# A change to a kernel

A Trainium2 kernel in raw Bass. Each change is traced through the code before it is run; then its result is given, and at the end why.

## The inputs

From the reference program:

~~~python
kernel_name = 'mk_adj_ffn_d1_adj_256_57b0e8'
~~~

The reference program's inputs, by name, type and shape:

~~~text
x: float32 [128, 128, 256]
adj: float32 [128, 128, 128]
L0_gnn_W: float32 [256, 256]
L0_gnn_a: float32 [512, 1]
L0_ffn_Wr: float32 [256, 8]
L0_ffn_br: float32 [8]
L0_ffn_W1: float32 [8, 256, 256]
L0_ffn_b1: float32 [8, 256]
L0_ffn_g1: float32 [8, 256]
L0_ffn_be1: float32 [8, 256]
L0_ffn_m1: float32 [8, 256]
L0_ffn_v1: float32 [8, 256]
L0_ffn_W2: float32 [8, 256, 256]
L0_ffn_b2: float32 [8, 256]
L0_ffn_g2: float32 [8, 256]
L0_ffn_be2: float32 [8, 256]
L0_ffn_m2: float32 [8, 256]
L0_ffn_v2: float32 [8, 256]
L0_ffn_Wo: float32 [8, 256, 256]
L0_ffn_bo: float32 [8, 256]
~~~

## The kernel

This version passes the check below. Parts that the changes do not touch are left out, as marked.

~~~python
from contextlib import ExitStack
import concourse.bass as bass
from concourse import mybir
F32 = mybir.dt.float32
F32R = mybir.dt.float32r
ALU = mybir.AluOpType
ACT = mybir.ActivationFunctionType
AX_X = mybir.AxisListType.X
P = 128
LN_EPS = 1e-5
ADJ_EPS = 1e-6
BN_EPS = 1e-3
SLOPE = 0.2
def wait(eng, sem, value):
    if isinstance(value, int) and value <= 0:
        return
    eng.wait_ge(sem, value)
def adj_ffn(nc, x, adj, gnn_w, gnn_a, wr, br, w1, b1, g1, be1, m1, v1, w2, b2, g2, be2, m2, v2, wo, bo, out):
    B, N, D = x.shape
    E = wr.shape[1]
    C = D // P
# ... lines 22 to 27 stand in the diff
    x_g = x.rearrange("(g b) n d -> g n b d", b=GB)
    adj_g = adj.rearrange("(g b) i j -> g i b j", b=GB)
    out_g = out.rearrange("(g b) n d -> g n b d", b=GB)
    x1_dram = nc.dram_tensor("x1_scratch", (G, P, GB * D), F32, kind="Internal").ap()
    with ExitStack() as ctx:
        def sb(name, shape, dt=F32, stack=ctx):
            return stack.enter_context(nc.sbuf_tensor(name, shape, dt))
        def sem(name, stack=ctx):
            return stack.enter_context(nc.semaphore(name))
        ident = sb("ident", [P, P])
        minus_half = sb("minus_half", [P, 2 * EC])
        eps_cols = sb("eps_cols", [P, GB])
        minus_one = sb("minus_one", [P, GB])
        w_hi = sb("w_hi", [P, NW, C, D], F32R)
# ... lines 42 to 47 stand in the diff
        setup_done = sem("setup_done")
        phase_a_done = sem("phase_a_done")
        with ExitStack() as sa:
            def sba(name, shape, dt=F32):
                return sb(name, shape, dt, sa)
            def ps(name, shape):
                return sa.enter_context(nc.psum_tensor(name, shape, F32))
            w_stage = [sba(f"w_stage{i}", [P, C, D]) for i in range(2)]
            bn_rows = sba("bn_rows", [EC, 2, 5, P])
            bn_in = sba("bn_in", [P, 2, 5, EC])
# ... lines 58 to 66 stand in the diff
            st1 = sba("st1", [P, GB, 6])
            mv1 = [sba(f"mv1_{i}", [P, GB, 2]) for i in range(2)]
            ve1 = sba("ve1", [P, GB])
            neg_mean1 = sba("neg_mean1", [P, GB])
            nb1 = [sba(f"nb1_{i}", [P, GB]) for i in range(2)]
# ... lines 72 to 103 stand in the diff
            w_slots_free = sem("w_slots_free", sa)
            small_loaded = sem("small_loaded", sa)
# ... lines 106 to 111 left out
            bnst1 = sem("bnst1", sa)
# ... lines 113 to 115 left out
            nb1_done = sem("nb1_done", sa)
            xn_done = sem("xn_done", sa)
            xT_ready = sem("xT_ready", sa)
# ... lines 119 to 126 stand in the diff
            neg_m_done = sem("neg_m_done", sa)
            bias_done = sem("bias_done", sa)
            e_max_done = sem("e_max_done", sa)
            e_done = sem("e_done", sa)
            p_done = sem("p_done", sa)
            pT_ready = sem("pT_ready", sa)
            pT_copied = sem("pT_copied", sa)
            h_ready = sem("h_ready", sa)
            rowsum_done = sem("rowsum_done", sa)
            rinv_done = sem("rinv_done", sa)
            x1_done = sem("x1_done", sa)
            x1_stored = [sem(f"x1_stored{i}", sa) for i in range(2)]
            bnst2 = sem("bnst2", sa)
            stats2_done = sem("stats2_done", sa)
# ... lines 141 to 148 stand in the diff
            w_dram = [w.rearrange("e (c p) n -> e p c n", p=P) for w in (w1, w2, wo)]
            def num(g):
                return 2 * g[0] + g[1]
            def ago(g, n):
                q = g[1] - n
                return (g[0] + q // 2, q % 2)
            def exists(g):
                return not isinstance(g[0], int) or 0 <= num(g) < G
            def over_groups(eng, step):
# ... lines 158 to 162 left out
                for i in range(2 * K1, G + 4):
                    step((i // 2, i % 2))
            def matrix(g):
                i = num(g) - 2 * K0
                return i if not isinstance(i, int) or 0 <= i < NW else None
            block = sa.enter_context(nc.Block())
            @block.sync
            def _(sp):
                def load_x(g):
                    p = g[1]
                    wait(sp, xn_done, num(g) - 1)
# ... lines 174 to 180 stand in the diff
                sp.dma_start(bo_sb[:, :], bo).then_inc(small_loaded, 16)
                for layer, rows in enumerate(((g1, b1, be1, m1, v1), (g2, b2, be2, m2, v2))):
                    for i, r in enumerate(rows):
                        sp.dma_start(bn_rows[:, layer, i, :],
                                     r.rearrange("e (c p) -> (e c) p", p=P)).then_inc(small_loaded, 16)
                def step(g, layer=None):
                    p = g[1]
                    if exists(ago(g, -2)):
                        load_x(ago(g, -2))
                    if layer is not None:
                        i = matrix(g)
                        sp.wait_ge(w_slots_free, i + 1)
                        sp.dma_start(w_stage[p][:, :, :], w_dram[layer][i - layer * E]).then_inc(w_loaded[p], 16)
                    if exists(g):
                        wait(sp, p_done, num(g) - 1)
                        sp.dma_start(adj_sb[p][:, :, :], adj_g[num(g)]).then_inc(adj_loaded[p], 16)
                    r = ago(g, 1)
# ... lines 198 to 204 stand in the diff
                                     ).then_inc(x1_stored[b[1]], 16)
                for i in range(2 * K0):
                    step((i // 2, i % 2))
                for layer in range(3):
                    with sp.Fori(K0 + layer * E // 2, K0 + (layer + 1) * E // 2) as k:
                        step((k, 0), layer)
                        step((k, 1), layer)
                for i in range(2 * K1, G + 4):
                    step((i // 2, i % 2))
                for p in range(2):
                    sp.wait_ge(x1_stored[p], 16 * (G // 2))
            @block.gpsimd
            def _(pool):
                nc.gpsimd.memset(ident[:, :], 0.0).then_inc(bn_step, 1)
                nc.gpsimd.memset(minus_half[:, :], -0.5).then_inc(w_slots_free, 2)
# ... lines 220 to 225 stand in the diff
                pool.wait_ge(setup_done, 1)
                def rstd_1(g):
                    p = g[1]
                    pool.wait_ge(stats1_done, num(g) + 1)
                    wait(pool, nb1_done, num(g))
                    nc.gpsimd.tensor_tensor(ve1[:, :], mv1[p][:, :, 1], eps_cols[:, :], ALU.add)
                    nc.gpsimd.tensor_tensor(neg_mean1[:, :], mv1[p][:, :, 0], minus_one[:, :],
                                            ALU.mult).then_inc(ve1_done, 1)
# ... lines 234 to 237 left out
                    nc.gpsimd.tensor_tensor(nb1[p][:, :], neg_mean1[:, :], rstd1[p][:, :],
                                            ALU.mult).then_inc(nb1_done, 1)
                pool.wait_ge(setup_copied, 4)
                exps = minus_half[:, :].rearrange("p (l n) -> p l n", l=2)
                scale = bn_cols[:, 0:4:2, :]
                shift = bn_cols[:, 1:4:2, :]
                nc.gpsimd.tensor_scalar(bn_tmp[:, 0], bn_in[:, :, 4, :], BN_EPS, None, ALU.add).then_inc(bn_step, 1)
                nc.gpsimd.tensor_tensor(bn_tmp[:, 2], bn_in[:, :, 1, :], bn_in[:, :, 3, :],
                                        ALU.subtract).then_inc(bn_step, 1)
# ... lines 247 to 249 left out
                nc.gpsimd.tensor_tensor(scale, bn_in[:, :, 0, :], bn_tmp[:, 1], ALU.mult).then_inc(bn_step, 1)
                pool.wait_ge(bn_step, 5)
                nc.gpsimd.tensor_tensor(bn_tmp[:, 3], bn_tmp[:, 2], scale, ALU.mult).then_inc(bn_step, 1)
# ... lines 253 to 266 stand in the diff
                        pool.wait_ge(ve2_done, num(t) + 1)
# ... lines 268 to 279 stand in the diff
                        nc.gpsimd.tensor_tensor(w_lo[:, i, :, :], w_stage[g[1]][:, :, :],
                                                w_hi[:, i, :, :].bitcast(F32), ALU.subtract).then_inc(w_slots_free, 1)
                over_groups(pool, step)
            @block.scalar
            def _(act):
                act.wait_ge(setup_T, 1)
                nc.scalar.activation(gwT[:, :, :], ps_h[:, 0:C, :], ACT.Copy).then_inc(setup_copied, 1)
                nc.scalar.activation(a_cols[:, :], ps_s[:, 0, 0:2 * C], ACT.Copy).then_inc(setup_copied, 1)
# ... lines 288 to 294 stand in the diff
                    act.wait_ge(nb1_done, num(g) + 1)
                    wait(act, xT_ready, num(g))
                    for b4 in range(GB):
                        last = nc.scalar.activation(xn[:, b4, :], x_sb[p][:, b4, :], ACT.Identity,
                                                    bias=nb1[p][:, b4:b4 + 1], scale=rstd1[p][:, b4:b4 + 1])
                    last.then_inc(xn_done, 1)
                def step(g):
                    p = g[1]
                    b = ago(g, 2)
                    if exists(b):
# ... lines 305 to 342 stand in the diff
                def stats_1(g):
                    wait(dve, stats1_done, num(g))
                    dve.wait_ge(x_loaded[g[1]], 16 * (g[0] + 1))
                    for b4 in range(GB):
                        last = nc.vector.bn_stats(st1[:, b4, :], x_sb[g[1]][:, b4, :])
                    last.then_inc(bnst1, 1)
                def aggregate_1(g):
                    for b4 in range(GB):
                        last = nc.vector.bn_aggr(mv1[g[1]][:, b4, :], st1[:, b4, :])
                    last.then_inc(stats1_done, 1)
                def aggregate_2(g):
                    for b4 in range(GB):
                        last = nc.vector.bn_aggr(mv2[g[1]][:, b4, :], st2[:, b4, :])
# ... lines 356 to 382 stand in the diff
                        wait(dve, pT_ready, num(a))
                        nc.vector.scalar_tensor_tensor(out=p_sb[:, :, :], in0=adj_sb[r][:, :, :], scalar=ADJ_EPS,
# ... lines 385 to 431 stand in the diff
                pe.wait_ge(setup_done, 1)
                pe.wait_ge(small_loaded, 16 * N_SMALL)
                for m in range(C):
                    for c in range(C):
                        nc.tensor.transpose(ps_h[:, m, c * P:(c + 1) * P], gw[:, c, m * P:(m + 1) * P], ident[:, :])
                for r in range(10):
                    nc.tensor.transpose(ps_bn[:, r, :], bn_rows[:, r // 5, r % 5, :], ident[0:EC, 0:EC])
                nc.tensor.transpose(ps_s[:, 0, 0:2 * C], a_rows[:, :], ident[0:2 * C, 0:2 * C]).then_inc(setup_T, 1)
                pe.wait_ge(setup_copied, 2)
                a_pair = a_cols[:, :].rearrange("p (k m) -> p m k", k=2)
                for c in range(C):
                    for m in range(C):
                        last = nc.tensor.matmul(ps_s[:, 1, 2 * c:2 * c + 2], gwT[:, m, c * P:(c + 1) * P],
# ... lines 445 to 506 stand in the diff
            neg_max = sbb("neg_max", [P, 1])
            e_w = sbb("e_w", [P, E])
            e_sum = sbb("e_sum", [P, 1])
            e_rinv = sbb("e_rinv", [P, 1])
            w_node = sbb("w_node", [P, E])
            w_nodeT = sbb("w_nodeT", [E, P])
            w_bc = sbb("w_bc", [P, E, P])
            bias_out = sbb("bias_out", [P, D])
            x1t = sbb("x1t", [P, GB, D])
            st = sbb("st", [P, GB, 6])
            mv = sbb("mv", [P, GB, 2])
            ve = sbb("ve", [P, GB])
            rstd = sbb("rstd", [P, GB])
            xnb = sbb("xnb", [P, GB, D])
            xT_hi = sbb("xT_hi", [P, C, T], F32R)
            xT_lo = sbb("xT_lo", [P, C, T], F32R)
            h1 = sbb("h1", [P, C, T])
            h1_hi = [sbb(f"h1_hi{i}", [P, C, T], F32R) for i in range(2)]
            h1_lo = [sbb(f"h1_lo{i}", [P, C, T], F32R) for i in range(2)]
            h2 = sbb("h2", [P, C, T])
            h2w = sbb("h2w", [P, C, T])
            h2_hi = [sbb(f"h2_hi{i}", [P, C, T], F32R) for i in range(2)]
            h2_lo = [sbb(f"h2_lo{i}", [P, C, T], F32R) for i in range(2)]
            yT = sbb("yT", [P, C, T])
            resb = sbb("resb", [P, GB, D])
            out_sb = sbb("out_sb", [P, GB, D])
            ps_l1 = psb("ps_l1", [P, C, T])
            ps_l2 = psb("ps_l2", [P, C, T])
            ps_y = psb("ps_y", [P, C, T])
            ps_t = psb("ps_t", [P, GB * D])
# ... lines 537 to 540 left out
            router = semb("router")
# ... lines 542 to 549 left out
            xT_ready = semb("xTb_ready")
# ... lines 551 to 586 left out
            def _(sp):
                def load_x1(t):
                    wait(sp, xnb_done, t)
                    sp.dma_start(x1t[:, :, :].rearrange("p b d -> p (b d)"), x1_dram[t]).then_inc(x1_loaded, 16)
                def first():
                    load_x1(0)
                def body(t, last):
                    if not last:
                        load_x1(t + 1)
                    wait(sp, out_done, t)
                    sp.dma_start(resb[:, :, :].rearrange("p b d -> p (b d)"), x1_dram[t]).then_inc(res_loaded_b, 16)
                    sp.wait_ge(out_done, t + 1)
                    sp.dma_start(out_g[t], out_sb[:, :, :]).then_inc(out_stored, 16)
                over_tiles(sp, first, body)
                sp.wait_ge(out_stored, 16 * G)
            @block.gpsimd
            def _(pool):
                def norm(t):
                    pool.wait_ge(stats_done, t + 1)
                    nc.gpsimd.tensor_tensor(ve[:, :], mv[:, :, 1], eps_cols[:, :], ALU.add).then_inc(ve_done, 1)
# ... lines 607 to 611 left out
                def body(t, last):
# ... lines 613 to 615 left out
                    nc.gpsimd.tensor_tensor(resb[:, :, :], resb[:, :, :],
                                            bias_out[:, None, :].to_broadcast([P, GB, D]),
                                            ALU.add).then_inc(resb_done, 1)
                over_tiles(pool, first, body)
            @block.scalar
            def _(act):
                def relu(u, psum, ready, h, done, row):
                    e = u[1]
                    for c in range(C):
                        act.wait_ge(ready, 2 * uno(u) + c + 1)
                        last = nc.scalar.activation(h[:, c, :], psum[:, c, :], ACT.Relu,
                                                    bias=bn_cols[:, row + 1, C * e + c:C * e + c + 1],
                                                    scale=bn_cols[:, row, C * e + c:C * e + c + 1])
                    last.then_inc(done, 1)
                def layer_1(u):
# ... lines 631 to 634 left out
                    nc.scalar.activation(h1_hi[u[1] % 2][:, :, :], h1[:, :, :], ACT.Copy).then_inc(hi1_done, 1)
                def layer_2(u):
# ... lines 637 to 640 left out
                    nc.scalar.activation(h2_hi[u[1] % 2][:, :, :], h2w[:, :, :], ACT.Copy).then_inc(hi2_done, 1)
                def x_high(t):
                    act.wait_ge(xT_ready, t + 1)
                    wait(act, l1_done, 2 * E * t)
                    nc.scalar.activation(xT_hi[:, :, :], ps_t_x, ACT.Copy).then_inc(xhi_done, 1)
                def y_copy(t):
                    act.wait_ge(l3_done, E * (t + 1))
                    wait(act, yT_ready, t)
                    nc.scalar.activation(yT[:, :, :], ps_y[:, :, :], ACT.Copy).then_inc(y_copied, 1)
                def first():
# ... lines 651 to 657 stand in the diff
                                         ACT.Copy).then_inc(router_act, 1)
                    nc.scalar.activation(w_nodeT[:, :], ps_y[0:E, 0, 0:P], ACT.Copy).then_inc(router_act, 1)
                    act.wait_ge(router_pe, 4)
                    nc.scalar.activation(bias_out[:, :], ps_y[:, 1, 0:D], ACT.Copy).then_inc(router_act, 2)
# ... lines 662 to 679 left out
            def _(dve):
# ... lines 681 to 689 left out
                def normalise(t):
                    dve.wait_ge(rstd_done, t + 1)
                    dve.wait_ge(stats_done, t + 1)
                    for b4 in range(GB):
                        last = nc.vector.tensor_scalar(xnb[:, b4, :], x1t[:, b4, :], mv[:, b4, 0:1],
                                                       rstd[:, b4:b4 + 1], ALU.subtract, ALU.mult)
                    last.then_inc(xnb_done, 1)
                def x_low(t):
                    dve.wait_ge(xhi_done, t + 1)
                    nc.vector.tensor_tensor(xT_lo[:, :, :], ps_t_x, xT_hi[:, :, :].bitcast(F32),
                                            ALU.subtract).then_inc(xlo_done, 1)
                def layer_1(u):
                    dve.wait_ge(hi1_done, uno(u) + 1)
                    p = u[1] % 2
                    nc.vector.tensor_tensor(h1_lo[p][:, :, :], h1[:, :, :], h1_hi[p][:, :, :].bitcast(F32),
                                            ALU.subtract).then_inc(lo1_done, 1)
                def layer_2(u):
# ... lines 707 to 709 left out
                    nc.vector.tensor_tensor(h2w[:, :, :].rearrange("p c (b n) -> p (c b) n", n=N),
                                            h2[:, :, :].rearrange("p c (b n) -> p (c b) n", n=N),
                                            w_bc[:, e:e + 1, :].to_broadcast([P, C * GB, N]),
                                            ALU.mult).then_inc(m2_done, 1)
                    dve.wait_ge(hi2_done, uno(u) + 1)
                    nc.vector.tensor_tensor(h2_lo[p][:, :, :], h2w[:, :, :], h2_hi[p][:, :, :].bitcast(F32),
                                            ALU.subtract).then_inc(lo2_done, 1)
                def out_add(t):
# ... lines 718 to 720 left out
                    nc.vector.tensor_tensor(out_sb[:, :, :], ps_t_y, resb[:, :, :], ALU.add).then_inc(out_done, 1)
                def first():
# ... lines 723 to 740 stand in the diff
                    layer_1((0, 0))
                    layer_1((0, 1))
# ... lines 743 to 763 left out
            def _(pe):
                def product(acc_ps, i, src_hi, src_lo, m, start, stop):
                    cols = slice(m * P, (m + 1) * P)
                    terms = [(w, s, c) for c in range(C) for w, s in ((w_hi, src_hi), (w_hi, src_lo), (w_lo, src_hi))]
                    for n, (w, s, c) in enumerate(terms):
                        mm = nc.tensor.matmul(acc_ps, w[:, i, c, cols], s[:, c, :], start=start and n == 0,
# ... lines 770 to 784 left out
                def layer_3(u):
# ... lines 786 to 789 left out
                    for m in range(C):
                        mm = product(ps_y[:, m, :], 2 * E + e, h2_hi[e % 2], h2_lo[e % 2], m, e == 0, e == E - 1)
                    mm.then_inc(l3_done, 1)
                def x_transpose(t):
                    pe.wait_ge(xnb_done, t + 1)
                    wait(pe, out_done, t - 1)
                    for c in range(C):
                        for b4 in range(GB):
                            last = nc.tensor.transpose(ps_t_x[:, c, b4 * N:(b4 + 1) * N],
                                                       xnb[:, b4, c * P:(c + 1) * P], ident[:, :])
                    last.then_inc(xT_ready, 1)
                def y_transpose(t):
                    pe.wait_ge(y_copied, t + 1)
                    pe.wait_ge(xlo_done, t + 2 if not (isinstance(t, int) and t == G - 1) else G)
                    for b4 in range(GB):
                        for m in range(C):
                            last = nc.tensor.transpose(ps_t_y[:, b4, m * P:(m + 1) * P],
# ... lines 807 to 813 stand in the diff
                    last.then_inc(router_pe, 1)
                    x_transpose(0)
                    pe.wait_ge(router_act, 1)
                    for c in range(C):
# ... lines 818 to 824 stand in the diff
                                         start=True, stop=True)
                    nc.tensor.transpose(ps_y[0:E, 0, 0:P], w_node[:, :], ident[:, :]).then_inc(router_pe, 1)
                    pe.wait_ge(router_act, 4)
                    nc.tensor.matmul(ps_y[:, 1, 0:D], w_nodeT[:, :], bo_sb[:, :], start=True,
# ... lines 829 to 865 left out
~~~

## The check

Each version is built for the chip and then run in the instruction-level simulator with its race detector on. The run must end, and the outputs must be finite and agree with the reference within bounds. A version can fail by a data race, a semaphore race, a deadlock, NaN or inf, wrong values, a read of memory that it has not written, or a refusal by the build. The simulator fills memory that was never written with NaN and refuses most reads of bytes that still belong to an earlier tile. The race detector takes semaphore waits and drains, with what follows from them, as order. Queue order serves between TensorE's matmuls and transposes, except in the row-tile case below; on another engine it does not order a compute instruction's write after an earlier compute instruction's read, whatever the distance. It also counts as data races, when nothing orders them, two engines on one PSUM bank and 32-partition quadrant, reads included; two matmuls from different row tiles of one tiling mode into one bank and quadrant; and two Pool instructions in which different Q7 cores both read or both write the same 16 partitions, the cores being counted from each operand's start partition. A wait on an engine's compute instruction covers its earlier compute instructions. Most reads of SBUF or PSUM bytes last written under another tensor's name are refused, padding included.

## Change 1, to the kernel above

~~~diff
--- before.py
+++ after.py
@@ -22,6 +22,7 @@
     GB = 4
     T = GB * N
     G = B // GB
+    HB = GB // 2
     EC = E * C
     NW = 3 * E
     assert N == P and T == 512 and G % 2 == 0
@@ -42,6 +43,7 @@
         w_lo = sb("w_lo", [P, NW, C, D], F32R)
         bn_cols = sb("bn_cols", [P, 4, EC])
         acc = sb("acc", [P, GB, D])
+        nb_acc = sb("nb_acc", [P, GB])
         wr_sb = sb("wr_sb", [P, C, E])
         br_sb = sb("br_sb", [P, E])
         bo_sb = sb("bo_sb", [E, D])
@@ -58,9 +60,8 @@
             bn_tmp = sba("bn_tmp", [P, 4, 2, EC])
             a_rows = sba("a_rows", [2 * C, P])
             a_cols = sba("a_cols", [P, 2 * C])
-            gw = sba("gw", [P, C, D])
+            gw = sba("gw", [P, C, D + 2])
             gwT = sba("gwT", [P, C, D])
-            va = sba("va", [P, C, 2])
             x_sb = [sba(f"x_sb{i}", [P, GB, D]) for i in range(2)]
             res = [sba(f"res{i}", [P, GB, D]) for i in range(2)]
             adj_sb = [sba(f"adj_sb{i}", [P, GB, N]) for i in range(2)]
@@ -72,32 +73,32 @@
             rstd1 = [sba(f"rstd1_{i}", [P, GB]) for i in range(2)]
             xn = sba("xn", [P, GB, D])
             xnT = sba("xnT", [P, C, T])
-            wh = [sba(f"wh{i}", [P, GB, D]) for i in range(2)]
-            s_sb = [sba(f"s_sb{i}", [P, GB, 2]) for i in range(2)]
+            wh = [sba(f"wh{i}", [P, GB, D + 2]) for i in range(2)]
             s2max = sba("s2max", [P, GB])
             neg_u = sba("neg_u", [P, GB])
             neg_m = sba("neg_m", [P, GB])
             exp_bias = [sba(f"exp_bias{i}", [P, 2, GB]) for i in range(2)]
-            e_sb = [sba(f"e_sb{i}", [P, 2, GB, N]) for i in range(2)]
+            e_sb = sba("e_sb", [P, 2, GB, N])
             e_max = sba("e_max", [P, GB, N])
             p_sb = sba("p_sb", [P, GB, N])
             pT = sba("pT", [P, GB, N])
             rowsum = sba("rowsum", [P, GB])
-            rinv = [sba(f"rinv{i}", [P, GB]) for i in range(2)]
+            rinv = sba("rinv", [P, GB])
             x1 = [sba(f"x1_{i}", [P, GB, D]) for i in range(2)]
             st2 = sba("st2", [P, GB, 6])
             mv2 = [sba(f"mv2_{i}", [P, GB, 2]) for i in range(2)]
             ve2 = sba("ve2", [P, GB])
             neg_mean2 = sba("neg_mean2", [P, GB])
             rstd2 = [sba(f"rstd2_{i}", [P, GB]) for i in range(2)]
-            nb2 = [sba(f"nb2_{i}", [P, GB]) for i in range(2)]
-            xn2 = [sba(f"xn2_{i}", [P, GB, D]) for i in range(2)]
-            ps_xT = ps("ps_xT", [P, C, T])
-            ps_wh = ps("ps_wh", [P, GB, D])
+            x1s_low = sba("x1s_low", [P, HB, D])
+            x1s_high = sba("x1s_high", [P, HB, D])
+            nb2 = sba("nb2", [P, GB])
+            ps_th = ps("ps_th", [P, GB * D])
+            ps_xT = ps_th[:, :].rearrange("p (c t) -> p c t", c=C)
+            ps_h = ps_th[:, :].rearrange("p (b d) -> p b d", b=GB)
+            ps_wh = ps("ps_wh", [P, GB, T])
             ps_pT = ps("ps_pT", [P, GB, N])
-            ps_h = ps("ps_h", [P, GB, D])
             ps_s = ps("ps_s", [P, GB, N])
-            ps_cols = ps_s[:, 0, 0:2 * GB].rearrange("p (b k) -> p b k", k=2)
             ps_bn = ps_pT[:, :, :].rearrange("p b n -> p (b n)")[:, 0:10 * EC].rearrange("p (r k) -> p r k", k=EC)
             w_loaded = [sem(f"w_loaded{i}", sa) for i in range(2)]
             w_hi_done = sem("w_hi_done", sa)
@@ -119,8 +120,6 @@
             xT_copied = sem("xT_copied", sa)
             wh_ready = sem("wh_ready", sa)
             wh_copied = sem("wh_copied", sa)
-            s_ready = sem("s_ready", sa)
-            s_copied = sem("s_copied", sa)
             s2b_ready = sem("s2b_ready", sa)
             s2max_done = sem("s2max_done", sa)
             neg_u_done = sem("neg_u_done", sa)
@@ -141,8 +140,10 @@
             ve2_done = sem("ve2_done", sa)
             rstd2_done = sem("rstd2_done", sa)
             nb2_done = sem("nb2_done", sa)
-            xn2_done = sem("xn2_done", sa)
-            acc_done = sem("acc_done", sa)
+            x1s_low_done = sem("x1s_low_done", sa)
+            x1s_high_done = sem("x1s_high_done", sa)
+            acc_low_done = sem("acc_low_done", sa)
+            acc_high_done = sem("acc_high_done", sa)
             N_SMALL = 10 + 5
             K0, K1 = 3, G // 2 - 1
             assert 2 * (K1 - K0) == NW and E % 2 == 0
@@ -174,7 +175,7 @@
                     sp.dma_start(x_sb[p][:, :, :], x_g[num(g)]).then_inc(x_loaded[p], 16)
                 load_x((0, 0))
                 load_x((0, 1))
-                sp.dma_start(gw[:, :, :], gnn_w.rearrange("(c p) n -> p c n", p=P)).then_inc(small_loaded, 16)
+                sp.dma_start(gw[:, :, 0:D], gnn_w.rearrange("(c p) n -> p c n", p=P)).then_inc(small_loaded, 16)
                 sp.dma_start(a_rows[:, :], gnn_a.rearrange("(r p) o -> r (p o)", p=P)).then_inc(small_loaded, 16)
                 sp.dma_start(wr_sb[:, :, :], wr.rearrange("(c p) e -> p c e", p=P)).then_inc(small_loaded, 16)
                 sp.dma_start(br_sb[:, :], br.partition_broadcast(P)).then_inc(small_loaded, 16)
@@ -198,7 +199,7 @@
                     if exists(r):
                         wait(sp, x1_done, num(r) - 1)
                         sp.dma_start(res[r[1]][:, :, :], x_g[num(r)]).then_inc(res_loaded[r[1]], 16)
-                    b = ago(g, 3)
+                    b = ago(g, 2)
                     if exists(b):
                         wait(sp, x1_done, num(b) + 1)
                         sp.dma_start(x1_dram[num(b)], x1[b[1]][:, :, :].rearrange("p b d -> p (b d)")
@@ -220,6 +221,7 @@
                 nc.gpsimd.memset(eps_cols[:, :], LN_EPS)
                 nc.gpsimd.memset(minus_one[:, :], -1.0)
                 nc.gpsimd.memset(acc[:, :, :], 0.0)
+                nc.gpsimd.memset(nb_acc[:, :], 0.0)
                 pool.wait_ge(bn_step, 1)
                 nc.gpsimd.affine_select(out=ident[:, :], in_=ident[:, :], compare_op=ALU.not_equal, fill=1.0,
                                         base=0, pattern=[[-1, P]], channel_multiplier=1).then_inc(setup_done, 1)
@@ -253,14 +255,20 @@
                 pool.wait_ge(bn_step, 6)
                 nc.gpsimd.tensor_tensor(shift, bn_tmp[:, 3], bn_in[:, :, 2, :], ALU.add)
                 def step(g):
-                    nxt = ago(g, -1)
+                    nxt = ago(g, -2)
                     if exists(nxt):
                         rstd_1(nxt)
-                    t = ago(g, 4)
+                    h = ago(g, 4)
+                    if exists(h):
+                        pool.wait_ge(x1s_low_done, num(h) + 1)
+                        wait(pool, acc_low_done, num(h))
+                        nc.gpsimd.tensor_tensor(acc[:, :HB, :], acc[:, :HB, :], x1s_low[:, :, :],
+                                                ALU.add).then_inc(acc_low_done, 1)
+                    t = ago(g, 3)
                     if exists(t):
                         p = t[1]
                         pool.wait_ge(stats2_done, num(t) + 1)
-                        wait(pool, nb2_done, num(t))
+                        wait(pool, acc_high_done, num(t))
                         nc.gpsimd.tensor_tensor(ve2[:, :], mv2[p][:, :, 1], eps_cols[:, :], ALU.add)
                         nc.gpsimd.tensor_tensor(neg_mean2[:, :], mv2[p][:, :, 0], minus_one[:, :],
                                                 ALU.mult).then_inc(ve2_done, 1)
@@ -268,12 +276,17 @@
                         nc.gpsimd.tensor_tensor(rstd2[p][:, :], ve2[:, :], minus_half[:, 0:GB],
                                                 ALU.pow).then_inc(rstd2_done, 1)
                         pool.wait_ge(rstd2_done, num(t) + 1)
-                        nc.gpsimd.tensor_tensor(nb2[p][:, :], neg_mean2[:, :], rstd2[p][:, :],
+                        nc.gpsimd.tensor_tensor(nb2[:, :], neg_mean2[:, :], rstd2[p][:, :],
                                                 ALU.mult).then_inc(nb2_done, 1)
-                        pool.wait_ge(xn2_done, num(t) + 1)
-                        wait(pool, acc_done, num(t))
-                        nc.gpsimd.tensor_tensor(acc[:, :, :], acc[:, :, :], xn2[t[1]][:, :, :],
-                                                ALU.add).then_inc(acc_done, 1)
+                        wait(pool, acc_high_done, num(t))
+                        nc.gpsimd.tensor_tensor(x1s_high[:, :, :], x1[p][:, HB:, :],
+                                                rstd2[p][:, HB:, None].to_broadcast([P, HB, D]),
+                                                ALU.mult).then_inc(x1s_high_done, 1)
+                        pool.wait_ge(nb2_done, num(t) + 1)
+                        nc.gpsimd.tensor_tensor(nb_acc[:, :], nb_acc[:, :], nb2[:, :], ALU.add)
+                        pool.wait_ge(x1s_high_done, num(t) + 1)
+                        nc.gpsimd.tensor_tensor(acc[:, HB:, :], acc[:, HB:, :], x1s_high[:, :, :],
+                                                ALU.add).then_inc(acc_high_done, 1)
                     i = matrix(g)
                     if i is not None:
                         pool.wait_ge(w_hi_done, i + 1)
@@ -288,7 +301,7 @@
                 nc.scalar.activation(bn_in[:, :, :, :].rearrange("p l i k -> p (l i) k"), ps_bn,
                                      ACT.Copy).then_inc(setup_copied, 1)
                 act.wait_ge(setup_T, 2)
-                nc.scalar.activation(va[:, :, :], ps_s[:, 1, 0:2 * C].rearrange("p (c k) -> p c k", k=2),
+                nc.scalar.activation(gw[:, :, D:D + 2], ps_s[:, 1, 0:2 * C].rearrange("p (c k) -> p c k", k=2),
                                      ACT.Copy).then_inc(setup_copied, 1)
                 def normalise(g):
                     p = g[1]
@@ -305,38 +318,40 @@
                         act.wait_ge(pT_ready, num(b) + 1)
                         wait(act, h_ready, num(b))
                         nc.scalar.activation(pT[:, :, :], ps_pT[:, :, :], ACT.Copy).then_inc(pT_copied, 1)
+                    t = ago(g, 4)
+                    if exists(t):
+                        act.wait_ge(rstd2_done, num(t) + 1)
+                        wait(act, acc_low_done, num(t))
+                        for b4 in range(HB):
+                            last = nc.scalar.activation(x1s_low[:, b4, :], x1[t[1]][:, b4, :], ACT.Copy,
+                                                        scale=rstd2[t[1]][:, b4:b4 + 1])
+                        last.then_inc(x1s_low_done, 1)
                     nxt = ago(g, -1)
                     if exists(nxt):
                         normalise(nxt)
-                    t = ago(g, 4)
-                    if exists(t):
-                        act.wait_ge(nb2_done, num(t) + 1)
-                        wait(act, acc_done, num(t) - 1)
+                    a = ago(g, 1)
+                    if exists(a):
+                        r = a[1]
+                        act.wait_ge(bias_done, num(a) + 1)
+                        wait(act, e_max_done, num(a))
                         for b4 in range(GB):
-                            last = nc.scalar.activation(xn2[t[1]][:, b4, :], x1[t[1]][:, b4, :], ACT.Identity,
-                                                        bias=nb2[t[1]][:, b4:b4 + 1], scale=rstd2[t[1]][:, b4:b4 + 1])
-                        last.then_inc(xn2_done, 1)
-                    if exists(g):
-                        act.wait_ge(bias_done, num(g) + 1)
-                        wait(act, p_done, num(g) - 1)
-                        for b4 in range(GB):
-                            nc.scalar.activation(e_sb[p][:, 0, b4, :], ps_s[:, b4, :], ACT.Exp,
-                                                 bias=exp_bias[p][:, 0, b4:b4 + 1])
-                            last = nc.scalar.activation(e_sb[p][:, 1, b4, :], ps_s[:, b4, :], ACT.Exp,
-                                                        bias=exp_bias[p][:, 1, b4:b4 + 1], scale=SLOPE)
+                            nc.scalar.activation(e_sb[:, 0, b4, :], ps_s[:, b4, :], ACT.Exp,
+                                                 bias=exp_bias[r][:, 0, b4:b4 + 1])
+                            last = nc.scalar.activation(e_sb[:, 1, b4, :], ps_s[:, b4, :], ACT.Exp,
+                                                        bias=exp_bias[r][:, 1, b4:b4 + 1], scale=SLOPE)
                         last.then_inc(e_done, 1)
-                    if exists(nxt):
-                        act.wait_ge(xT_ready, num(nxt) + 1)
-                        wait(act, wh_ready, num(nxt))
-                        nc.scalar.activation(xnT[:, :, :], ps_xT[:, :, :], ACT.Copy).then_inc(xT_copied, 1)
-                    if exists(g):
-                        act.wait_ge(wh_ready, num(g) + 1)
-                        wait(act, h_ready, num(g) - 1)
-                        nc.scalar.activation(wh[p][:, :, :], ps_wh[:, :, :], ACT.Copy).then_inc(wh_copied, 1)
                     i = matrix(g)
                     if i is not None:
                         act.wait_ge(w_loaded[p], 16 * (g[0] - K0 + 1))
                         nc.scalar.activation(w_hi[:, i, :, :], w_stage[p][:, :, :], ACT.Copy).then_inc(w_hi_done, 1)
+                    if exists(g):
+                        act.wait_ge(wh_ready, num(g) + 1)
+                        wait(act, h_ready, num(g) - 1)
+                        nc.scalar.activation(wh[p][:, :, :], ps_wh[:, :, 0:D + 2], ACT.Copy).then_inc(wh_copied, 1)
+                    if exists(nxt):
+                        act.wait_ge(xT_ready, num(nxt) + 1)
+                        wait(act, wh_ready, num(nxt))
+                        nc.scalar.activation(xnT[:, :, :], ps_xT, ACT.Copy).then_inc(xT_copied, 1)
                 over_groups(act, step)
             @block.vector
             def _(dve):
@@ -356,27 +371,59 @@
                     last.then_inc(stats2_done, 1)
                 def step(g):
                     p = g[1]
-                    b = ago(g, 3)
+                    a = ago(g, 1)
+                    r = a[1]
+                    if exists(a):
+                        dve.wait_ge(s2b_ready, num(a) + 1)
+                        nc.vector.tensor_reduce(s2max[:, :], ps_s[:, :, :], AX_X, ALU.max).then_inc(s2max_done, 1)
+                        dve.wait_ge(s2max_done, num(a) + 1)
+                        nc.vector.scalar_tensor_tensor(out=neg_u[:, :], in0=s2max[:, :], scalar=-1.0,
+                                                       in1=wh[r][:, :, D], op0=ALU.mult,
+                                                       op1=ALU.subtract).then_inc(neg_u_done, 1)
+                        dve.wait_ge(neg_u_done, num(a) + 1)
+                        nc.vector.scalar_tensor_tensor(out=neg_m[:, :], in0=neg_u[:, :], scalar=SLOPE,
+                                                       in1=neg_u[:, :], op0=ALU.mult,
+                                                       op1=ALU.min).then_inc(neg_m_done, 1)
+                        dve.wait_ge(neg_m_done, num(a) + 1)
+                        wait(dve, e_done, num(a) - 1)
+                        nc.vector.tensor_tensor(exp_bias[r][:, 0, :], wh[r][:, :, D], neg_m[:, :], ALU.add)
+                        nc.vector.scalar_tensor_tensor(out=exp_bias[r][:, 1, :], in0=wh[r][:, :, D], scalar=SLOPE,
+                                                       in1=neg_m[:, :], op0=ALU.mult,
+                                                       op1=ALU.add).then_inc(bias_done, 1)
+                    nxt = ago(g, -2)
+                    if exists(nxt):
+                        stats_1(nxt)
+                    b = ago(g, 2)
                     q = b[1]
+                    t = ago(g, 3)
+                    if exists(nxt):
+                        dve.wait_ge(bnst1, num(nxt) + 1)
+                        wait(dve, nb1_done, num(nxt) - 1)
+                    if exists(t):
+                        dve.wait_ge(bnst2, num(t) + 1)
+                        wait(dve, nb2_done, num(t) - 1)
+                    if exists(b):
+                        dve.wait_ge(rowsum_done, num(b) + 1)
+                        nc.vector.reciprocal(rinv[:, :], rowsum[:, :]).then_inc(rinv_done, 1)
+                    if exists(nxt):
+                        aggregate_1(nxt)
+                    if exists(t):
+                        aggregate_2(t)
                     if exists(b):
                         dve.wait_ge(h_ready, num(b) + 1)
                         dve.wait_ge(rinv_done, num(b) + 1)
                         dve.wait_ge(res_loaded[q], 16 * (b[0] + 1))
                         wait(dve, x1_stored[q], 16 * b[0])
-                        wait(dve, xn2_done, num(b) - 1)
+                        wait(dve, x1s_low_done, num(b) - 1)
+                        wait(dve, x1s_high_done, num(b) - 1)
                         for b4 in range(GB):
                             last = nc.vector.scalar_tensor_tensor(out=x1[q][:, b4, :], in0=ps_h[:, b4, :],
-                                                                  scalar=rinv[q][:, b4:b4 + 1], in1=res[q][:, b4, :],
+                                                                  scalar=rinv[:, b4:b4 + 1], in1=res[q][:, b4, :],
                                                                   op0=ALU.mult, op1=ALU.add)
                         last.then_inc(x1_done, 1)
-                    if exists(g):
-                        dve.wait_ge(s_ready, num(g) + 1)
-                        nc.vector.tensor_copy(s_sb[p][:, :, :], ps_cols).then_inc(s_copied, 1)
-                    a = ago(g, 1)
-                    r = a[1]
                     if exists(a):
                         dve.wait_ge(e_done, num(a) + 1)
-                        nc.vector.tensor_tensor(e_max[:, :, :], e_sb[r][:, 0, :, :], e_sb[r][:, 1, :, :],
+                        nc.vector.tensor_tensor(e_max[:, :, :], e_sb[:, 0, :, :], e_sb[:, 1, :, :],
                                                 ALU.max).then_inc(e_max_done, 1)
                         dve.wait_ge(e_max_done, num(a) + 1)
                         dve.wait_ge(adj_loaded[r], 16 * (a[0] + 1))
@@ -385,47 +432,14 @@
                                                        in1=e_max[:, :, :], op0=ALU.add,
                                                        op1=ALU.mult).then_inc(p_done, 1)
                         dve.wait_ge(p_done, num(a) + 1)
+                        wait(dve, rinv_done, num(a))
                         nc.vector.tensor_reduce(rowsum[:, :], p_sb[:, :, :], AX_X, ALU.add).then_inc(rowsum_done, 1)
-                    if exists(g):
-                        dve.wait_ge(s2b_ready, num(g) + 1)
-                        nc.vector.tensor_reduce(s2max[:, :], ps_s[:, :, :], AX_X, ALU.max).then_inc(s2max_done, 1)
-                        dve.wait_ge(s2max_done, num(g) + 1)
-                        dve.wait_ge(s_copied, num(g) + 1)
-                        nc.vector.scalar_tensor_tensor(out=neg_u[:, :], in0=s2max[:, :], scalar=-1.0,
-                                                       in1=s_sb[p][:, :, 0], op0=ALU.mult,
-                                                       op1=ALU.subtract).then_inc(neg_u_done, 1)
-                        dve.wait_ge(neg_u_done, num(g) + 1)
-                        nc.vector.scalar_tensor_tensor(out=neg_m[:, :], in0=neg_u[:, :], scalar=SLOPE,
-                                                       in1=neg_u[:, :], op0=ALU.mult,
-                                                       op1=ALU.min).then_inc(neg_m_done, 1)
-                        dve.wait_ge(neg_m_done, num(g) + 1)
-                        wait(dve, e_done, num(g) - 1)
-                        nc.vector.tensor_tensor(exp_bias[p][:, 0, :], s_sb[p][:, :, 0], neg_m[:, :], ALU.add)
-                        nc.vector.scalar_tensor_tensor(out=exp_bias[p][:, 1, :], in0=s_sb[p][:, :, 0], scalar=SLOPE,
-                                                       in1=neg_m[:, :], op0=ALU.mult,
-                                                       op1=ALU.add).then_inc(bias_done, 1)
-                    nxt = ago(g, -2)
-                    if exists(nxt):
-                        stats_1(nxt)
                     if exists(b):
                         wait(dve, stats2_done, num(b))
                         dve.wait_ge(x1_done, num(b) + 1)
                         for b4 in range(GB):
                             last = nc.vector.bn_stats(st2[:, b4, :], x1[q][:, b4, :])
                         last.then_inc(bnst2, 1)
-                    if exists(nxt):
-                        dve.wait_ge(bnst1, num(nxt) + 1)
-                        wait(dve, nb1_done, num(nxt) - 1)
-                    if exists(b):
-                        dve.wait_ge(bnst2, num(b) + 1)
-                        wait(dve, nb2_done, num(b) - 1)
-                    if exists(a):
-                        dve.wait_ge(rowsum_done, num(a) + 1)
-                        nc.vector.reciprocal(rinv[r][:, :], rowsum[:, :]).then_inc(rinv_done, 1)
-                    if exists(nxt):
-                        aggregate_1(nxt)
-                    if exists(b):
-                        aggregate_2(b)
                 over_groups(dve, step)
             @block.tensor
             def _(pe):
@@ -445,62 +459,62 @@
                                                 a_pair[:, m, :], start=(m == 0), stop=(m == C - 1))
                 last.then_inc(setup_T, 1)
                 pe.wait_ge(setup_copied, 4)
+                def project(g, graphs):
+                    for b4 in graphs:
+                        for c in range(C):
+                            mm = nc.tensor.matmul(ps_wh[:, b4, 0:D + 2], xnT[:, c, b4 * N:(b4 + 1) * N],
+                                                  gw[:, c, :], start=(c == 0), stop=(c == C - 1))
+                    return mm
                 def step(g):
-                    p = g[1]
+                    a = ago(g, 1)
                     b = ago(g, 2)
-                    q = b[1]
+                    nxt = ago(g, -1)
                     if exists(b):
                         pe.wait_ge(p_done, num(b) + 1)
                         wait(pe, pT_copied, num(b))
                         for b4 in range(GB):
                             last = nc.tensor.transpose(ps_pT[:, b4, :], p_sb[:, b4, :], ident[:, :])
                         last.then_inc(pT_ready, 1)
+                    if exists(a):
+                        pe.wait_ge(wh_copied, num(a) + 1)
+                        wait(pe, e_done, num(a))
+                        wait(pe, s2max_done, num(a))
+                        for b4 in range(GB):
+                            last = nc.tensor.matmul(ps_s[:, b4, :], wh[a[1]][:, b4, D + 1:D + 2].to_broadcast([P, P]),
+                                                    ident[:, :], start=True, stop=True)
+                        last.then_inc(s2b_ready, 1)
                     if exists(g):
                         pe.wait_ge(xT_copied, num(g) + 1)
-                        wait(pe, e_done, num(g))
-                        wait(pe, s2max_done, num(g))
+                        wait(pe, wh_copied, num(g))
+                        project(g, range(GB // 2))
+                    if exists(b):
+                        pe.wait_ge(pT_copied, num(b) + 1)
+                        pe.wait_ge(wh_copied, num(b) + 1)
+                        wait(pe, x1_done, num(b))
+                        pe.wait_ge(xT_copied, min(num(g) + 1, G) if isinstance(g[0], int) else num(g) + 1)
                         for b4 in range(GB):
-                            for c in range(C):
-                                last = nc.tensor.matmul(ps_cols[:, b4, :], xnT[:, c, b4 * N:(b4 + 1) * N],
-                                                        va[:, c, :], start=(c == 0), stop=(c == C - 1))
-                        last.then_inc(s_ready, 1)
-                        wait(pe, wh_copied, num(g))
-                        def project(graphs):
-                            for b4 in graphs:
-                                for c in range(C):
-                                    mm = nc.tensor.matmul(ps_wh[:, b4, :], xnT[:, c, b4 * N:(b4 + 1) * N],
-                                                          gw[:, c, :], start=(c == 0), stop=(c == C - 1))
-                            return mm
-                        project(range(GB // 2))
-                        pe.wait_ge(s_copied, num(g) + 1)
-                        for b4 in range(GB):
-                            last = nc.tensor.matmul(ps_s[:, b4, :], s_sb[p][:, b4, 1:2].to_broadcast([P, P]),
-                                                    ident[:, :], start=True, stop=True)
-                        last.then_inc(s2b_ready, 1)
-                        project(range(GB // 2, GB)).then_inc(wh_ready, 1)
-                    nxt = ago(g, -1)
+                            last = nc.tensor.matmul(ps_h[:, b4, :], pT[:, b4, :], wh[b[1]][:, b4, 0:D], start=True,
+                                                    stop=True)
+                        last.then_inc(h_ready, 1)
+                    if exists(g):
+                        project(g, range(GB // 2, GB)).then_inc(wh_ready, 1)
                     if exists(nxt):
                         pe.wait_ge(xn_done, num(nxt) + 1)
                         wait(pe, xT_copied, num(nxt))
+                        wait(pe, x1_done, num(b) + 1)
                         for c in range(C):
                             for b4 in range(GB):
                                 last = nc.tensor.transpose(ps_xT[:, c, b4 * N:(b4 + 1) * N],
                                                            xn[:, b4, c * P:(c + 1) * P], ident[:, :])
                         last.then_inc(xT_ready, 1)
-                    if exists(b):
-                        pe.wait_ge(pT_copied, num(b) + 1)
-                        pe.wait_ge(wh_copied, num(b) + 1)
-                        wait(pe, x1_done, num(b))
-                        for b4 in range(GB):
-                            last = nc.tensor.matmul(ps_h[:, b4, :], pT[:, b4, :], wh[q][:, b4, :], start=True,
-                                                    stop=True)
-                        last.then_inc(h_ready, 1)
                 over_groups(pe, step)
         with ExitStack() as sbk:
             def sbb(name, shape, dt=F32):
                 return sb(name, shape, dt, sbk)
             def psb(name, shape):
                 return sbk.enter_context(nc.psum_tensor(name, shape, F32))
+            feat_sum = sbb("feat_sum", [P, D])
+            nb_sum = sbb("nb_sum", [P, 1])
             feat = sbb("feat", [P, D])
             featT = sbb("featT", [P, C, P])
             logits = sbb("logits", [P, E])
@@ -651,7 +665,7 @@
                     act.wait_ge(router_pe, 1)
                     nc.scalar.activation(featT[:, :, :], ps_l1[:, 0, 0:D].rearrange("p (c n) -> p c n", c=C),
                                          ACT.Copy, scale=1.0 / B).then_inc(router_act, 1)
-                    act.wait_ge(router, 4)
+                    act.wait_ge(router, 5)
                     nc.scalar.activation(e_w[:, :], logits[:, :], ACT.Exp, bias=neg_max[:, :]).then_inc(router_act, 1)
                     act.wait_ge(router_pe, 3)
                     nc.scalar.activation(w_bc[:, :, :], ps_l2[:, :, :].rearrange("p c (e n) -> p (c e) n", n=P),
@@ -723,18 +737,22 @@
                     norm(0)
                     dve.wait_ge(bnst, 1)
                     aggregate(0)
-                    nc.vector.tensor_reduce(feat[:, :], acc[:, :, :].rearrange("p b d -> p d b"), AX_X,
+                    nc.vector.tensor_reduce(nb_sum[:, :], nb_acc[:, :], AX_X, ALU.add)
+                    nc.vector.tensor_reduce(feat_sum[:, :], acc[:, :, :].rearrange("p b d -> p d b"), AX_X,
+                                            ALU.add).then_inc(router, 1)
+                    dve.wait_ge(router, 1)
+                    nc.vector.tensor_scalar(feat[:, :], feat_sum[:, :], nb_sum[:, :], None,
                                             ALU.add).then_inc(router, 1)
                     normalise(0)
                     dve.wait_ge(router_pe, 2)
                     nc.vector.tensor_tensor(logits[:, :], ps_l1[:, 1, 0:E], br_sb[:, :], ALU.add).then_inc(router, 1)
-                    dve.wait_ge(router, 2)
+                    dve.wait_ge(router, 3)
                     nc.vector.tensor_reduce(neg_max[:, :], logits[:, :], AX_X, ALU.max, negate=True).then_inc(router, 2)
                     dve.wait_ge(router_act, 2)
                     nc.vector.reduce_sum(e_sum[:, :], e_w[:, :], AX_X).then_inc(router, 1)
-                    dve.wait_ge(router, 5)
+                    dve.wait_ge(router, 6)
                     nc.vector.reciprocal(e_rinv[:, :], e_sum[:, :]).then_inc(router, 1)
-                    dve.wait_ge(router, 6)
+                    dve.wait_ge(router, 7)
                     nc.vector.tensor_scalar(w_node[:, :], e_w[:, :], e_rinv[:, :], None, ALU.mult).then_inc(router, 1)
                     dve.wait_ge(router_act, 4)
                     x_low(0)
@@ -807,7 +825,7 @@
                                                        yT[:, m, b4 * N:(b4 + 1) * N], ident[:, :])
                     last.then_inc(yT_ready, 1)
                 def first():
-                    pe.wait_ge(router, 1)
+                    pe.wait_ge(router, 2)
                     for c in range(C):
                         last = nc.tensor.transpose(ps_l1[:, 0, c * P:(c + 1) * P], feat[:, c * P:(c + 1) * P],
                                                    ident[:, :])
@@ -818,7 +836,7 @@
                         last = nc.tensor.matmul(ps_l1[:, 1, 0:E], featT[:, c, :], wr_sb[:, c, :],
                                                 start=(c == 0), stop=(c == C - 1))
                     last.then_inc(router_pe, 1)
-                    pe.wait_ge(router, 7)
+                    pe.wait_ge(router, 8)
                     w_out = ps_l2[:, :, :].rearrange("p c (e n) -> p (c e) n", n=P)
                     for e in range(E):
                         nc.tensor.matmul(w_out[:, e, :], w_node[:, e:e + 1].to_broadcast([P, P]), ident[:, :],
~~~

### Trace

1. Hunks in order.
   - HB = 2. A persistent nb_acc is added.
   - gw and wh widen to D+2 columns. va and s_sb go.
   - e_sb, rinv and nb2 become single. xn2 gives way to x1s_low and x1s_high.
   - PSUM: ps_th is shared by ps_xT and ps_h, and ps_wh is [P, 4, 512].
   - Semaphores: s_ready, s_copied, xn2_done and acc_done leave; x1s_low/high_done and acc_low/high_done enter.
   - SP: the gw load is narrower, and the x1 store moves from g-3 to g-2.
   - Pool: rstd_1 moves to g+2, with low acc at g-4 and LN2 plus high acc at g-3.
   - ACT: va goes into gw; exps move to g-1; x1s_low is added; order changes.
   - DVE: softmax bias moves to g-1, x1 to g-2, and aggregate_2 to g-3.
   - PE: s moves to g-1, and h to the middle of the step.
   - Phase B: feat_sum and nb_sum are added, and router counts rise by one.

2. Space. With D = 256, ps_th is 4096 B (2 banks), ps_wh 8192 B (4), ps_pT 1 and ps_s 1: 8 in all. Each `ps_wh[:, b4, 0:D + 2]` has 258 fp32 inside one bank. Phase A SBUF shrinks (xn2 8 KiB and half of e_sb leave, x1s adds 4 KiB); phase B gains about 1 KiB.

3. Setup. Who writes gw's last columns before PE reads `gw[:, c, :]`? ACT writes `gw[:, :, D:D + 2]` with the fourth setup_copied, and PE has `pe.wait_ge(setup_copied, 4)`. Columns 0:D came by DMA under small_loaded. Column D is k=0 (s1) and D+1 is k=1, as later read.

4. Start of the loops. The first lines of over_groups are not printed. DVE's only stats_1 call is `nxt = ago(g, -2)` in step, so group 0 already needed trip -2; Pool's shift to -2 fits the same range. The last trip is G+3, where h = G-1.

5. Shared ps_th. PE step g writes h(g-2) after `pe.wait_ge(xT_copied, ...)` reaches num(g)+1, so ACT has finished reading xT(g). It writes xT(g+1) after `wait(pe, x1_done, num(b) + 1)`, so DVE has read h(g-2). At g = -1 that value is -2 and is skipped, with no h yet. At g = 2 it is 1. At g = G and G+1 the min gives G, the total of xT copies, so no hang. ACT and DVE reads of these banks are thus separated both ways.

6. ps_s. PE s(a) waits for e_done num(a) and s2max_done num(a). DVE reduces after s2b_ready; ACT's Exp follows bias_done, later than the reduce. There are no simultaneous reads. ps_wh has PE and ACT only, under wh_ready and wh_copied.

7. wh reuse. ACT writes wh[p] for g after h_ready num(g)-1, covering PE's h and the earlier s reads of g-2. Do DVE's reads of column D of g-2 race? They end with bias_done g-1, which ACT awaited in step g-1 for its exps. Ordered.

8. DVE small buffers.
   - rinv: written in step g after step g-1 waited on x1_done.
   - rowsum: guarded by `wait(dve, rinv_done, num(a))`.
   - p_sb: the old rowsum read is covered by rowsum_done num(b)+1, and PE's read by pT_ready.
   - neg_m: the old exp_bias reads are covered through e_done of the previous step, since ACT waited on bias_done.
   - e_sb: single, ACT waits e_max_done num(a), and only e_max reads it.
   - st2: step g runs aggregate_2(g-3), then bn_stats(g-2) waits stats2_done num(b) = g-2, met by that aggregate.

9. Pool nb1/rstd1, now one step earlier: can rstd_1(g+2) overwrite what normalise(g) still reads? Lines 234 to 237 are not printed, but stats1_done for g+2 follows x_loaded, and load_x waits `xn_done, num(g) - 1`, which for group g+2 is g+1, hence normalise(g) complete. Closed without the hidden lines.

10. Pool LN2.
    - rstd2[p] for t=g-3 overwrites t-2's. ACT's read of t-2 is covered because the block for h = t-1 already waited x1s_low_done num(h)+1; the Pool's own reads by acc_high_done num(t).
    - nb2's old read by the nb_acc add precedes the awaited acc_high add.
    - nb_acc's memset precedes affine_select, whose setup_done Pool waits.
    - mv2: DVE waits nb2_done t-1.
    - x1s_high: `wait(pool, acc_high_done, num(t))`, then its own done count. All operands are SBUF and start at partition 0, so cores match.

11. x1 reuse. DVE's x1(b) waits for x1s_low_done and x1s_high_done at b-1, meaning group b-2, and for x1_stored 16*b[0]. ACT reads x1[t] after rstd2_done, which follows stats2_done and x1_done. SP's store of g-2 waits x1_done num(b)+1.

12. Deadlock, middle trip g=10.
    - PE s(9) needs wh(9) and e(8), both of ACT step 9. DVE bias(9) follows; stats_1(12) needs SP's load, which needs normalise(10), ACT step 9.
    - ACT step 10: pT(8), then x1s_low(6) needing rstd2(6) of Pool step 9, then normalise(11) needing nb1(11) of Pool step 9, then exps(9).
    - PE h(8) needs pT(8) and x1(7). DVE x1(8) needs h(8), res(8) of SP step 9, x1s_low(6) and x1s_high(6).
    - PE xT(11) needs x1(8); ACT wh(10) and xnT(11) follow.
    - Pool step 10 needs stats1(12), x1s_low(6), stats2(7) of DVE step 10, and w_hi. SP's store needs x1(8). SP's matrix 4 needs w_slots_free 5, met by Pool step 8.
    - No cycle.

13. Phase B. router counts: feat_sum 1, feat 2, logits 3, neg_max 5, e_sum 6, e_rinv 7, w_node 8. The printed waits are 1, 2, 3, 5, 6, 7, 8. nb_sum is issued before feat_sum, so wait 1 covers it. Pool ended on an unawaited acc add before as well as now.

14. Values. The sum of x1*rstd2 + nb2 over graphs equals acc low/high plus the per-partition sum of nb_acc over all four columns. Halves :2 and 2: cover GB, and h and t both reach G-1. featT still scales by 1/B.

15. Operand rules. ACT.Copy with a [P,1] scale is new here. The Trainium skill ("ScalarE activation tables: per-element evaluation and per-set limits") gives Copy its own operand handling, yet says scale may be a per-partition SBUF pointer. Bias stays immediate. This is the small remaining doubt for the build. Pool's broadcast `[:, HB:, None]` is a zero-step read and legal.

16. Forecast: no fault found. The riskiest access is xT overwriting h in ps_th, closed by `wait(pe, x1_done, num(b) + 1)` and, the other way, by the xT_copied wait. A pass is expected, with residual risk in the Copy scale operand and the unprinted lines.

Verdict before the run: it passes the check (chance of passing: 87 in 100).

### Result

The version passed the check.

## Why change 1 passed

A near version failed with a data race:

~~~text
PsumBankConflict: PSUM bank conflict (core 0): Activation READ(ps_wh) and the earlier DVE READ(ps_wh) both use PSUM bank 2, partitions 0-31, and nothing orders them: the earlier instruction is DVE instruction #25 and engine Activation is only synchronized with DVE instructions through #16.
Prior Instruction I-1117 : DVE TensorCopy wait:S[wh_ready]>=1 out=[dt.float32@s_sb0_set:[[8, 128], [1, 8]]] in=[dt.float32@ps_wh_set+256:[[2048, 128], [512, 4], [1, 2]]]  update:S[s_copied]++1
[cut]
~~~

From that version to this one (the hunks that bear on the fault; 3 others are left out):

~~~diff
--- before.py
+++ after.py
@@ -350,5 +348,5 @@
                         act.wait_ge(wh_ready, num(g) + 1)
                         wait(act, h_ready, num(g) - 1)
-                        nc.scalar.activation(wh[p][:, :, :], ps_wh[:, :, 0:D], ACT.Copy).then_inc(wh_copied, 1)
+                        nc.scalar.activation(wh[p][:, :, :], ps_wh[:, :, 0:D + 2], ACT.Copy).then_inc(wh_copied, 1)
                     if exists(nxt):
                         act.wait_ge(xT_ready, num(nxt) + 1)
@@ -380,7 +378,6 @@
                         nc.vector.tensor_reduce(s2max[:, :], ps_s[:, :, :], AX_X, ALU.max).then_inc(s2max_done, 1)
                         dve.wait_ge(s2max_done, num(a) + 1)
-                        dve.wait_ge(s_copied, num(a) + 1)
                         nc.vector.scalar_tensor_tensor(out=neg_u[:, :], in0=s2max[:, :], scalar=-1.0,
-                                                       in1=s_sb[r][:, :, 0], op0=ALU.mult,
+                                                       in1=wh[r][:, :, D], op0=ALU.mult,
                                                        op1=ALU.subtract).then_inc(neg_u_done, 1)
                         dve.wait_ge(neg_u_done, num(a) + 1)
@@ -390,6 +387,6 @@
                         dve.wait_ge(neg_m_done, num(a) + 1)
                         wait(dve, e_done, num(a) - 1)
-                        nc.vector.tensor_tensor(exp_bias[r][:, 0, :], s_sb[r][:, :, 0], neg_m[:, :], ALU.add)
-                        nc.vector.scalar_tensor_tensor(out=exp_bias[r][:, 1, :], in0=s_sb[r][:, :, 0], scalar=SLOPE,
+                        nc.vector.tensor_tensor(exp_bias[r][:, 0, :], wh[r][:, :, D], neg_m[:, :], ALU.add)
+                        nc.vector.scalar_tensor_tensor(out=exp_bias[r][:, 1, :], in0=wh[r][:, :, D], scalar=SLOPE,
                                                        in1=neg_m[:, :], op0=ALU.mult,
                                                        op1=ALU.add).then_inc(bias_done, 1)
@@ -425,7 +422,4 @@
                                                                   op0=ALU.mult, op1=ALU.add)
                         last.then_inc(x1_done, 1)
-                    if exists(g):
-                        dve.wait_ge(wh_ready, num(g) + 1)
-                        nc.vector.tensor_copy(s_sb[p][:, :, :], ps_wh[:, :, D:D + 2]).then_inc(s_copied, 1)
                     if exists(a):
                         dve.wait_ge(e_done, num(a) + 1)
@@ -483,9 +477,9 @@
                         last.then_inc(pT_ready, 1)
                     if exists(a):
-                        pe.wait_ge(s_copied, num(a) + 1)
+                        pe.wait_ge(wh_copied, num(a) + 1)
                         wait(pe, e_done, num(a))
                         wait(pe, s2max_done, num(a))
                         for b4 in range(GB):
-                            last = nc.tensor.matmul(ps_s[:, b4, :], s_sb[a[1]][:, b4, 1:2].to_broadcast([P, P]),
+                            last = nc.tensor.matmul(ps_s[:, b4, :], wh[a[1]][:, b4, D + 1:D + 2].to_broadcast([P, P]),
                                                     ident[:, :], start=True, stop=True)
                         last.then_inc(s2b_ready, 1)
@@ -493,5 +487,4 @@
                         pe.wait_ge(xT_copied, num(g) + 1)
                         wait(pe, wh_copied, num(g))
-                        wait(pe, s_copied, num(g))
                         project(g, range(GB // 2))
                     if exists(b):
~~~

The easiest place to break was `ps_wh`, whose banks now also hold the two score columns D and D+1.

In the near version, DVE took those columns with `nc.vector.tensor_copy(s_sb[p][:, :, :], ps_wh[:, :, D:D + 2])`, while ACT copied `ps_wh[:, :, 0:D]`. Both waited for `wh_ready`, ACT also for an earlier group's `h_ready`, and neither waited for the other. The message names the DVE TensorCopy and an Activation READ of `ps_wh` in bank 2, partitions 0-31. The ACT side is likely the `wh` copy, though its id is cut.

The columns are disjoint, but the bank is shared. The PSUM page counts read against read on one bank and quadrant as a collision, and the message applies the same rule.

Here ACT alone reads the banks: `nc.scalar.activation(wh[p][:, :, :], ps_wh[:, :, 0:D + 2], ACT.Copy).then_inc(wh_copied, 1)`. DVE and PE take the scores from SBUF `wh`. PE waits with `pe.wait_ge(wh_copied, num(a) + 1)`. DVE follows through `s2b_ready`, which PE raises after that wait. PE refills the banks only after `wait(pe, wh_copied, num(g))`.

On `ps_s`, DVE reduces before raising `bias_done`, and ACT's Exp waits for `bias_done`, so those two reads are ordered.

On a chip. No chip run of this version is shown, and a pass in the simulator leaves that open.

The trace in hindsight. The forecast was right. Step 6 decided it: "ps_wh has PE and ACT only, under wh_ready and wh_copied", with the `ps_s` reads ordered through `bias_done`. Step 7 closed the new `wh` reuse. No step that the verdict rests on proved false. Step 1 misread two hunks, without effect: `aggregate_2` did not move to g-3, since the old code already ran it on `ago(g, 3)`, and the `gw` load is no narrower, since it still fills D columns, now of a wider tile. The final step picked `ps_th` as riskiest; the near version's failure lay in `ps_wh`, which step 6 had covered in one line. The pass settles for this build and simulator the `ACT.Copy` scale operand of step 15, the loop start assumed in step 4 and the handover from phase A. Step 4 leaned on left-out lines; step 9 reached its order without them.

To carry over. When extra columns are packed into a PSUM tile so that one matmul yields two results, list every engine that reads each bank: two engines reading disjoint columns of one bank and quadrant after the same ready semaphore still collide unless a wait orders them.
